# Layer-0 theta and bias columns transposed on VectorE before the first pooling, and the first in-loop key chunk pair issued whole in step 0

A Trainium2 kernel in Tile, reviewed for correctness before it was run.

## The reference

~~~python
import numpy as np
import jax
import jax.numpy as jnp
def _softmax(x, axis=-1):
    return jax.nn.softmax(x, axis=axis)
def _gelu(x):
    return jax.nn.gelu(x, approximate=True)
def _silu(x):
    return jax.nn.silu(x)
def _sigmoid(x):
    return jax.nn.sigmoid(x)
def _layernorm(x, axis=-1, eps=1e-5):
    m = jnp.mean(x, axis=axis, keepdims=True)
    v = jnp.var(x, axis=axis, keepdims=True)
    return (x - m) / jnp.sqrt(v + eps)
def _scatter_add(tgt, idx, src, axis=0):
    return tgt.at[idx].add(src)
def _segment_sum(src, seg, n):
    return jax.ops.segment_sum(src, seg, n)
kernel_name = 'mk_conv_seq_d2_conv_nhwc96_6575f0'
def setup_inputs(seed: int = 0):
    np.random.seed(seed)
    _w = jnp.asarray
    def _rec_inputs():
        import jax
        import jax.numpy as jnp
        _gk = jax.random.key(seed)
        x = -0.0001732 + 1 * jax.random.normal(jax.random.fold_in(_gk, 1), (4, 128, 96, 96), jnp.float32)
        return x
    x = _rec_inputs()
    def _L0_conv_setup():
        import jax, jax.numpy as jnp
        import numpy as np
        B, C, CI, H, W = (4, 128, 64, 96, 96)
        SS = 2
        BN_EPS = 1e-05
        def conv1x1(x, w, b):
            return jnp.einsum('bchw,oc->bohw', x, w) + b[None, :, None, None]
        def maxpool2(x):
            b, c, h, w = x.shape
            return x.reshape(b, c, h // 2, 2, w // 2, 2).max(axis=(3, 5))
        key = jax.random.key(seed)
        ks = jax.random.split(key, 12)
        s_in = 1.0 / np.sqrt(C)
        s_ci = 1.0 / np.sqrt(CI)
        return {'x': jax.random.normal(ks[0], (B, C, H, W), jnp.float32), 'g_w': jax.random.normal(ks[1], (CI, C), jnp.float32) * s_in, 'g_b': jax.random.normal(ks[2], (CI,), jnp.float32) * 0.01, 'theta_w': jax.random.normal(ks[3], (CI, C), jnp.float32) * s_in, 'theta_b': jax.random.normal(ks[4], (CI,), jnp.float32) * 0.01, 'phi_w': jax.random.normal(ks[5], (CI, C), jnp.float32) * s_in, 'phi_b': jax.random.normal(ks[6], (CI,), jnp.float32) * 0.01, 'W_w': jax.random.normal(ks[7], (C, CI), jnp.float32) * s_ci, 'W_b': jax.random.normal(ks[8], (C,), jnp.float32) * 0.01, 'bn_gamma': jax.random.normal(ks[9], (C,), jnp.float32) * 0.1 + 1.0, 'bn_beta': jax.random.normal(ks[10], (C,), jnp.float32) * 0.1, 'bn_mean': jax.random.normal(ks[11], (C,), jnp.float32) * 0.1, 'bn_var': jax.random.uniform(jax.random.fold_in(key, 99), (C,), jnp.float32, 0.5, 1.5)}
    _L0_conv_all = _L0_conv_setup()
    _L0_conv_in = {k: v for k, v in _L0_conv_all.items() if k in ('g_w', 'g_b', 'theta_w', 'theta_b', 'phi_w', 'phi_b', 'W_w', 'W_b', 'bn_gamma', 'bn_beta', 'bn_mean', 'bn_var', )}
    del _L0_conv_all
    def _L1_conv_setup():
        import jax, jax.numpy as jnp
        import numpy as np
        B, C, CI, H, W = (4, 128, 64, 96, 96)
        SS = 2
        BN_EPS = 1e-05
        def conv1x1(x, w, b):
            return jnp.einsum('bchw,oc->bohw', x, w) + b[None, :, None, None]
        def maxpool2(x):
            b, c, h, w = x.shape
            return x.reshape(b, c, h // 2, 2, w // 2, 2).max(axis=(3, 5))
        key = jax.random.key(seed)
        ks = jax.random.split(key, 12)
        s_in = 1.0 / np.sqrt(C)
        s_ci = 1.0 / np.sqrt(CI)
        return {'x': jax.random.normal(ks[0], (B, C, H, W), jnp.float32), 'g_w': jax.random.normal(ks[1], (CI, C), jnp.float32) * s_in, 'g_b': jax.random.normal(ks[2], (CI,), jnp.float32) * 0.01, 'theta_w': jax.random.normal(ks[3], (CI, C), jnp.float32) * s_in, 'theta_b': jax.random.normal(ks[4], (CI,), jnp.float32) * 0.01, 'phi_w': jax.random.normal(ks[5], (CI, C), jnp.float32) * s_in, 'phi_b': jax.random.normal(ks[6], (CI,), jnp.float32) * 0.01, 'W_w': jax.random.normal(ks[7], (C, CI), jnp.float32) * s_ci, 'W_b': jax.random.normal(ks[8], (C,), jnp.float32) * 0.01, 'bn_gamma': jax.random.normal(ks[9], (C,), jnp.float32) * 0.1 + 1.0, 'bn_beta': jax.random.normal(ks[10], (C,), jnp.float32) * 0.1, 'bn_mean': jax.random.normal(ks[11], (C,), jnp.float32) * 0.1, 'bn_var': jax.random.uniform(jax.random.fold_in(key, 99), (C,), jnp.float32, 0.5, 1.5)}
    _L1_conv_all = _L1_conv_setup()
    _L1_conv_in = {k: v for k, v in _L1_conv_all.items() if k in ('g_w', 'g_b', 'theta_w', 'theta_b', 'phi_w', 'phi_b', 'W_w', 'W_b', 'bn_gamma', 'bn_beta', 'bn_mean', 'bn_var', )}
    del _L1_conv_all
    return {
        "x": x,
        "L0_conv_g_w": _L0_conv_in["g_w"],
        "L0_conv_g_b": _L0_conv_in["g_b"],
        "L0_conv_theta_w": _L0_conv_in["theta_w"],
        "L0_conv_theta_b": _L0_conv_in["theta_b"],
        "L0_conv_phi_w": _L0_conv_in["phi_w"],
        "L0_conv_phi_b": _L0_conv_in["phi_b"],
        "L0_conv_W_w": _L0_conv_in["W_w"],
        "L0_conv_W_b": _L0_conv_in["W_b"],
        "L0_conv_bn_gamma": _L0_conv_in["bn_gamma"],
        "L0_conv_bn_beta": _L0_conv_in["bn_beta"],
        "L0_conv_bn_mean": _L0_conv_in["bn_mean"],
        "L0_conv_bn_var": _L0_conv_in["bn_var"],
        "L1_conv_g_w": _L1_conv_in["g_w"],
        "L1_conv_g_b": _L1_conv_in["g_b"],
        "L1_conv_theta_w": _L1_conv_in["theta_w"],
        "L1_conv_theta_b": _L1_conv_in["theta_b"],
        "L1_conv_phi_w": _L1_conv_in["phi_w"],
        "L1_conv_phi_b": _L1_conv_in["phi_b"],
        "L1_conv_W_w": _L1_conv_in["W_w"],
        "L1_conv_W_b": _L1_conv_in["W_b"],
        "L1_conv_bn_gamma": _L1_conv_in["bn_gamma"],
        "L1_conv_bn_beta": _L1_conv_in["bn_beta"],
        "L1_conv_bn_mean": _L1_conv_in["bn_mean"],
        "L1_conv_bn_var": _L1_conv_in["bn_var"],
    }
def reference(x, L0_conv_g_w, L0_conv_g_b, L0_conv_theta_w, L0_conv_theta_b, L0_conv_phi_w, L0_conv_phi_b, L0_conv_W_w, L0_conv_W_b, L0_conv_bn_gamma, L0_conv_bn_beta, L0_conv_bn_mean, L0_conv_bn_var, L1_conv_g_w, L1_conv_g_b, L1_conv_theta_w, L1_conv_theta_b, L1_conv_phi_w, L1_conv_phi_b, L1_conv_W_w, L1_conv_W_b, L1_conv_bn_gamma, L1_conv_bn_beta, L1_conv_bn_mean, L1_conv_bn_var):
    import jax
    import jax.numpy as jnp
    def _L0_conv_ref(x, g_w, g_b, theta_w, theta_b, phi_w, phi_b, W_w, W_b, bn_gamma, bn_beta, bn_mean, bn_var):
        import jax, jax.numpy as jnp
        import numpy as np
        B, C, CI, H, W = (4, 128, 64, 96, 96)
        SS = 2
        BN_EPS = 1e-05
        def conv1x1(x, w, b):
            return jnp.einsum('bchw,oc->bohw', x, w) + b[None, :, None, None]
        def maxpool2(x):
            b, c, h, w = x.shape
            return x.reshape(b, c, h // 2, 2, w // 2, 2).max(axis=(3, 5))
        b = x.shape[0]
        g_x = maxpool2(conv1x1(x, g_w, g_b)).reshape(b, CI, -1).transpose(0, 2, 1)
        theta_x = conv1x1(x, theta_w, theta_b).reshape(b, CI, -1).transpose(0, 2, 1)
        phi_x = maxpool2(conv1x1(x, phi_w, phi_b)).reshape(b, CI, -1)
        f = jnp.einsum('bqc,bck->bqk', theta_x, phi_x)
        attn = jax.nn.softmax(f, axis=-1)
        y = jnp.einsum('bqk,bkc->bqc', attn, g_x)
        y = y.transpose(0, 2, 1).reshape(b, CI, H, W)
        W_y = conv1x1(y, W_w, W_b)
        inv = bn_gamma * jax.lax.rsqrt(bn_var + BN_EPS)
        W_y = W_y * inv[None, :, None, None] + (bn_beta - bn_mean * inv)[None, :, None, None]
        return W_y + x
    def _L1_conv_ref(x, g_w, g_b, theta_w, theta_b, phi_w, phi_b, W_w, W_b, bn_gamma, bn_beta, bn_mean, bn_var):
        import jax, jax.numpy as jnp
        import numpy as np
        B, C, CI, H, W = (4, 128, 64, 96, 96)
        SS = 2
        BN_EPS = 1e-05
        def conv1x1(x, w, b):
            return jnp.einsum('bchw,oc->bohw', x, w) + b[None, :, None, None]
        def maxpool2(x):
            b, c, h, w = x.shape
            return x.reshape(b, c, h // 2, 2, w // 2, 2).max(axis=(3, 5))
        b = x.shape[0]
        g_x = maxpool2(conv1x1(x, g_w, g_b)).reshape(b, CI, -1).transpose(0, 2, 1)
        theta_x = conv1x1(x, theta_w, theta_b).reshape(b, CI, -1).transpose(0, 2, 1)
        phi_x = maxpool2(conv1x1(x, phi_w, phi_b)).reshape(b, CI, -1)
        f = jnp.einsum('bqc,bck->bqk', theta_x, phi_x)
        attn = jax.nn.softmax(f, axis=-1)
        y = jnp.einsum('bqk,bkc->bqc', attn, g_x)
        y = y.transpose(0, 2, 1).reshape(b, CI, H, W)
        W_y = conv1x1(y, W_w, W_b)
        inv = bn_gamma * jax.lax.rsqrt(bn_var + BN_EPS)
        W_y = W_y * inv[None, :, None, None] + (bn_beta - bn_mean * inv)[None, :, None, None]
        return W_y + x
    def _gn(v, G=32, eps=1e-5):
        B_, H_, W_, C_ = v.shape
        g = v.reshape(B_, H_, W_, G, C_ // G)
        m = jnp.mean(g, axis=(1, 2, 4), keepdims=True)
        s = jnp.var(g, axis=(1, 2, 4), keepdims=True)
        return ((g - m) / jnp.sqrt(s + eps)).reshape(v.shape)
    def _ln_c(v, eps=1e-6):
        m = jnp.mean(v, axis=-1, keepdims=True)
        s = jnp.var(v, axis=-1, keepdims=True)
        return (v - m) / jnp.sqrt(s + eps)
    def _ln_t(v, eps=1e-5):
        m = jnp.mean(v, axis=-1, keepdims=True)
        s = jnp.var(v, axis=-1, keepdims=True)
        return (v - m) / jnp.sqrt(s + eps)
    def _to_tokens(v):
        B_, H_, W_, C_ = v.shape
        return v.reshape(B_, H_ * W_, C_)
    def _from_tokens(t, like):
        return t.reshape(like.shape)
    x = _L0_conv_ref(x, L0_conv_g_w, L0_conv_g_b, L0_conv_theta_w, L0_conv_theta_b, L0_conv_phi_w, L0_conv_phi_b, L0_conv_W_w, L0_conv_W_b, L0_conv_bn_gamma, L0_conv_bn_beta, L0_conv_bn_mean, L0_conv_bn_var)
    x = _L1_conv_ref(x, L1_conv_g_w, L1_conv_g_b, L1_conv_theta_w, L1_conv_theta_b, L1_conv_phi_w, L1_conv_phi_b, L1_conv_W_w, L1_conv_W_b, L1_conv_bn_gamma, L1_conv_bn_beta, L1_conv_bn_mean, L1_conv_bn_var)
    return x
~~~

## The kernel before

This version passed the check below.

Parts that the change does not touch are left out, as marked.

~~~python
from contextlib import ExitStack
import concourse.bass as bass
import concourse.tile as tile
from concourse import mybir
from concourse.bass import ts
from concourse.masks import make_identity
from concourse._compat import with_exitstack
F32 = mybir.dt.float32
I32 = mybir.dt.int32
AF = mybir.ActivationFunctionType
ALU = mybir.AluOpType
AX = mybir.AxisListType
PSUM = bass.MemoryType.PSUM
P = 128
B, C, CI, H, W = 4, 128, 64, 96, 96
HW = H * W
NK = (H // 2) * (W // 2)
QT = 512
NQ = HW // QT
KT = 128
NKT = NK // KT
GT = 6
CC = 4 * W
MC = 384
NMC = NK // MC
BN_EPS = 1e-5
PARAMS = ["g_w", "g_b", "theta_w", "theta_b", "phi_w", "phi_b", "W_w", "W_b",
          "bn_gamma", "bn_beta", "bn_mean", "bn_var"]
PT = 2 * QT
NP = HW // PT
KB = 2
NB = NKT // KB
FIRST = 6
NU = 4
UB = 3
UN = 4 * W
UK = UN // 4
TB = NKT // 2
STEPS = (8, 9, 11, 12, 14, 17, 20, 23)
THETAS = 6
ALONE = (1, 10)
LOADS = (4, 12)
STORE = 3
DRAIN = 15
FOLDS = (8, 9, 11, 12, 15), (17, 18, 20, 21, 24)
HALVES = (11, 1)
SOON = 8
NORM, PROJECT = (1, 11), (3, 13)
PREPARE = (1, 4, 10)
SQ = 32
EXPS = 5
WARM = (5, 3)
CYCLE = 2 * NB
ORDER = ((0, 0), (1, 0), (0, 1), (2, 0), (1, 1), (3, 0), (2, 1), (3, 1))
SHIFT = 35.0
SUM_MIN, SUM_MAX = 1e-20, 1e30
@with_exitstack
def shifted_blocks(ctx: ExitStack, tc: tile.TileContext, x: bass.AP, layers, out: bass.AP, flag):
    nc = tc.nc
    const = ctx.enter_context(tc.tile_pool(name="const", bufs=1))
    prep = ctx.enter_context(tc.tile_pool(name="prep", bufs=1))
    xp = ctx.enter_context(tc.tile_pool(name="xp", bufs=3))
    kvp = ctx.enter_context(tc.tile_pool(name="kvp", bufs=2))
    work = ctx.enter_context(tc.tile_pool(name="work", bufs=2))
    rowp = ctx.enter_context(
        tc.tile_pool(name="rowp", bufs=2, space=bass.MemoryType.DRAM)
    )
    ps_sc = ctx.enter_context(tc.tile_pool(name="ps_sc", bufs=2, space=PSUM))
    ps_av = ctx.enter_context(tc.tile_pool(name="ps_av", bufs=1, space=PSUM))
    ps_misc = ctx.enter_context(tc.tile_pool(name="ps_misc", bufs=2, space=PSUM))
# ... lines 71 to 73 left out
    kept = const.tile([P, UN], F32, name="kept")
    ident, first_rows, late_rows = (kept[:, ts(i, P)] for i in range(3))
    make_identity(nc, ident)
    eps = const.tile([P, 1], F32, name="eps")
    nc.vector.memset(eps, BN_EPS)
    nshift = const.tile([P, 1], F32, name="nshift")
    nc.vector.memset(nshift, -SHIFT)
    ones = const.tile([P, CI], F32, name="ones")
    nc.vector.memset(ones, 1.0)
    notes = const.tile([P, len(ORDER) * NP + 1, 2], F32, name="notes")
    nc.vector.memset(notes, 0.0)
    stage = const.tile([P, NK], F32, name="stage")
    pooled = const.tile([P, 2, UB * UK], F32, name="pooled")
    sums = [const.tile([P, 2, UN], F32, name=f"sums_{i}") for i in range(2)]
    parts = const.tile([P, SQ], F32, name="parts")
    nc.vector.memset(parts, 1.0)
    limits = const.tile([P, 2], F32, name="limits")
    for i, limit in enumerate((SUM_MAX, 1.0 / SUM_MIN)):
        nc.vector.memset(limits[:, i : i + 1], limit)
    def new_x(b):
        return xp.tile([C, HW], F32, tag="x", name=f"x_{b}")
# ... lines 95 to 104 left out
    def transposed(src, rows, cols, name, ps=None):
        if ps is None:
            ps = ps_misc.tile([P, QT], F32, tag="misc", name=f"{name}_ps")
        nc.tensor.transpose(ps[:cols, :rows], src, ident[:rows, :rows])
        t = const.tile([cols, rows], F32, name=name)
        nc.vector.tensor_copy(t, ps[:cols, :rows])
        return t
    def turned(dst, src):
        squares = [(i, j) for i in range(src.shape[0] // SQ) for j in range(src.shape[1] // SQ)]
        def step(some):
            for i, j in some:
                nc.vector.transpose(dst[ts(j, SQ), ts(i, SQ)], src[ts(i, SQ), ts(j, SQ)])
        return [lambda n=n: step(squares[n : n + 4]) for n in range(0, len(squares), 4)]
    class Layer:
        def __init__(self, l, p):
            self.l, self.p, self.col = l, p, {}
        def load_gphi(self, engines):
            self.gphi_nat = prep.tile([2 * CI, C], F32, tag="gphi_nat", name=f"gphi_nat_{self.l}")
            for i, key in enumerate(("g", "phi")):
                engines[i].dma_start(out=self.gphi_nat[ts(i, CI), :], in_=self.p[f"{key}_w"])
        def load_theta(self, engine):
            self.theta_nat = prep.tile([CI, C], F32, tag="theta_nat", name=f"theta_nat_{self.l}")
            engine.dma_start(out=self.theta_nat, in_=self.p["theta_w"])
        def load_W(self, engine):
            self.W_nat = prep.tile([C, CI], F32, tag="W_nat", name=f"W_nat_{self.l}")
            engine.dma_start(out=self.W_nat, in_=self.p["W_w"])
            self.g_b = prep.tile([C, CI], F32, tag="g_b", name=f"g_b_{self.l}")
            engine.dma_start(out=self.g_b, in_=self.p["g_b"].partition_broadcast(C))
        def make_std(self):
            self.std = prep.tile([C, 1], F32, name=f"std_{self.l}")
            nc.scalar.activation(self.std, self.col["bn_var"], AF.Sqrt, bias=eps)
        def make_gphi(self):
            self.gphi = transposed(self.gphi_nat, 2 * CI, C, f"gphiT_{self.l}")
        def make_theta(self, ps=None):
            self.theta = transposed(self.theta_nat, CI, C, f"thetaT_{self.l}", ps=ps)
        def make_scale(self):
# ... lines 141 to 143 left out
        def steps_gphi(self):
            self.gphi = const.tile([C, 2 * CI], F32, name=f"gphiT_{self.l}")
            return turned(self.gphi, self.gphi_nat)
        def steps_mixed(self):
            low, high = slice(0, CI), slice(CI, P)
            g, phi = slice(0, CI), slice(CI, 2 * CI)
            m = self.mixed = const.tile([P, 7, CI], F32, name=f"mixed_{self.l}")
# ... lines 151 to 175 left out
        def steps_theta(self):
            self.theta = const.tile([C, CI], F32, name=f"thetaT_{self.l}")
            return turned(self.theta, self.theta_nat)
        def steps_W(self):
            self.W = const.tile([2 * CI, C], F32, name=f"WT_{self.l}")
            self.W_bn = prep.tile([C, CI], F32, tag="W_bn", name=f"W_bn_{self.l}")
            self.inv = prep.tile([C, 1], F32, name=f"inv_{self.l}")
            twice = lambda: nc.scalar.copy(self.W[CI:, :], self.W[:CI, :])
            return [self.make_scale] + turned(self.W[:CI, :], self.W_bn) + [twice, self.make_shift]
        def make_shift(self):
            nc.vector.tensor_mul(self.g_b, self.g_b, self.W_bn)
            through = prep.tile([C, 1], F32, name=f"through_{self.l}")
            nc.vector.tensor_reduce(through, self.g_b, AX.X, ALU.add)
            shift = const.tile([C, 1], F32, name=f"shift_{self.l}")
# ... lines 190 to 194 left out
            self.shift = shift
    def columns(wanted, name, engine, rows=None):
        if rows is None:
            rows = prep.tile([SQ, C], F32, name=f"rows_{name}")
        nc.vector.memset(rows, 0.0)
        for i, (w, key) in enumerate(wanted):
            n = w.p[key].shape[0]
            for h in range(C // n):
                engine.dma_start(out=rows[i : i + 1, ts(h, n)], in_=as_row(w.p[key]))
        def make(ps=None):
            if ps is None:
                cols = const.tile([C, SQ], F32, name=f"cols_{name}")
                for step in turned(cols, rows):
                    step()
            else:
                cols = transposed(rows[: len(wanted), :], len(wanted), C, f"cols_{name}", ps=ps)
            for i, (w, key) in enumerate(wanted):
                w.col[key] = cols[:, i : i + 1]
        return make
    def two_banks(name):
        return [ps_misc.tile([P, QT], F32, tag="misc", name=f"{name}_{i}") for i in range(2)]
    def crosswise(part, take):
        def half(step):
            for c in range(2):
                for i in range(2):
                    out, lhsT, rhs = part(i, ts(i ^ step, CI), c)
                    nc.tensor.matmul(out, lhsT=lhsT, rhs=rhs, start=step == 0, stop=step == 1)
        return (lambda: half(0)), (lambda: half(1)), take
    class Block:
        def __init__(self, xt, w, store, name):
            self.xt, self.w, self.store, self.name = xt, w, store, name
            self.whole, self.gphi = False, stage
        def begin_keys(self):
            name = self.name
            self.phi = kvp.tile([P, NK], F32, tag="phi", name=f"phi_{name}")
            self.gT = kvp.tile([P, NKT, CI], F32, tag="gT", name=f"gT_{name}")
            self.centre = kvp.tile([P, 1], F32, tag="centre", name=f"centre_{name}")
            if not self.whole:
                self.thetas = rowp.tile([P, HW // 2], F32, tag="thetas", name=f"thetas_{name}")
        def keys_of(self, k, c, h):
            if self.whole:
                return self.phi[ts(h, CI), ts(2 * k + c, CI)]
            plane = h if k < TB else 1 - h
            return self.planes()[ts(h, CI), plane, ts(2 * (k % TB) + c, CI)]
        def planes(self):
            return self.phi.rearrange("p (i n) -> p i n", i=2)
        def chunk(self, k, rows):
            first, height, left, width = ((0, 8, 0, 64), (8, 8, 0, 64), (0, 16, 64, 32))[k % 3]
            first += k // 3 * 16
            pixels = self.xt[rows, :].rearrange("p (h w) -> p h w", w=W)
            return pixels[:, first : first + height, left : left + width]
        def pool(self, k, ps):
            w = self.chunk(k, slice(0, CI)).shape[2] // 2
            nc.vector.tensor_reduce(
# ... lines 249 to 252 left out
            )
        def products(self, k, ps, upper=True, lower=True):
            pixels = self.chunk(k, slice(0, P))
            n = pixels.shape[1] // 2
            some = slice(0 if upper else n, 2 * n if lower else n)
            cols = slice(0 if upper else QT // 2, QT if lower else QT // 2)
            for c in range(2):
                nc.tensor.matmul(
                    ps[ts(c, CI), cols], lhsT=self.w.gphi[:, ts(c, CI)],
                    rhs=pixels[:, some, :], start=True, stop=True,
                )
        def banks(self, j):
            if j % 2 == 0:
                return two_banks(f"gphi_ps_{self.name}_{j}")
            ps = ps_sc.tile([P, PT], F32, tag="sc", name=f"gphi_ps_{self.name}_{j}")
            return [ps[:, ts(i, QT)] for i in range(2)]
        def pooled(self, j):
            pss = self.banks(j)
            for step in (self.products, self.pool):
                for i in range(2):
                    step(j * KB + i, pss[i])
        def pooled_first(self, between):
            pss = self.banks(0) + self.banks(1)
            self.products(0, pss[0])
            self.products(2, pss[2], lower=False)
            between()
            self.pool(0, pss[0])
            self.products(1, pss[1])
            self.pool(1, pss[1])
            self.products(2, pss[2], upper=False)
            self.products(3, pss[3])
            return pss[2:]
        def chunks(self, j):
            pss = two_banks(f"gphi_ps_{self.name}_{j}")
            def part(i, rows, c):
                return (
                    pss[i][ts(c, CI), :], self.w.gphi[rows, ts(c, CI)],
                    self.chunk(j * KB + i, rows),
                )
            def take():
                for i in range(2):
                    self.pool(j * KB + i, pss[i])
            return crosswise(part, take)
        def singly(self, j):
            pss = two_banks(f"gphi_ps_{self.name}_{j}")
            products = [lambda i=i: self.products(j * KB + i, pss[i]) for i in range(2)]
            pools = [lambda i=i: self.pool(j * KB + i, pss[i]) for i in range(2)]
            return products[0], pools[0], products[1], pools[1]
        def centring(self, n):
            centre, gphi = self.centre, self.gphi
            nc.vector.tensor_reduce(centre[CI:, :], gphi[CI:, : n * KT], AX.X, ALU.add)
            nc.vector.tensor_scalar(
                centre[CI:, :], centre[CI:, :], -1.0 / (n * KT), None, ALU.mult
            )
        def centred(self, keys):
            nc.scalar.activation(
                self.phi[CI:, keys], self.gphi[CI:, keys], AF.Identity, bias=self.centre[CI:, :]
# ... lines 310 to 312 left out
        def batch(self, j):
            self.centred(ts(j, KB * KT))
            self.copied(ts(j, KB * KT))
        def square(self, i, k):
            tiles = ts(i, GT)
# ... lines 318 to 322 left out
    class Unit:
        def __init__(self, blk, u):
            self.blk, self.u, self.name = blk, u, f"{blk.name}_{u}"
            self.s = stage.rearrange("p (i n) -> p i n", n=UN)
            self.opens = u % 2 == 0
            self.steps = (
                (self.shared, self.shared_sum), (self.second, self.second_sum),
                (self.third, self.third_sum), (self.fourth, self.fourth_sum),
                (self.fifth, self.fifth_sum), (self.sixth, self.sixth_sum),
# ... lines 332 to 335 left out
        def pixels(self, j, rows, u=None):
            halves = self.blk.xt[rows, :].rearrange("p (c n) -> p c n", c=2)
            return halves[:, :, ts(UB * (self.u if u is None else u) + j, UN)]
        def build(self):
            low, high = slice(0, CI), slice(CI, P)
            one, two = sums
            def load(dst, src):
                return lambda: nc.sync.dma_start(out=dst(), in_=src())
            def add(dst, src):
                return lambda: nc.gpsimd.dma_start(out=dst(), in_=src(), accum_op=ALU.add)
            def x(j, rows):
                return lambda: self.pixels(j, rows)
            def of(tile, rows):
                return lambda: tile[rows]
            following = load(of(two, low), lambda: self.pixels(0, high, self.u + 1))
            return [
                (2, load(of(two, high), x(0, low))),
# ... lines 353 to 367 left out
        def both(self, *some):
            self.pss = two_banks(f"unit_ps_{self.name}")
            self.A, self.B = (ps[:, :UN] for ps in self.pss)
            for c in range(2):
# ... lines 372 to 382 left out
        def shared_sum(self):
            nc.scalar.copy(self.s[:, 5, :], self.B)
            nc.scalar.copy(kept, self.A)
        def second(self):
            low, high = slice(0, CI), slice(CI, P)
            self.both(
# ... lines 389 to 399 left out
        def third_sum(self):
            first = self.s[:, 5, :] if self.opens else kept
            nc.vector.tensor_add(self.s[:, 5, :], first, self.A)
            nc.vector.tensor_sub(self.s[:, 2, :], self.s[:, 1, :], self.B)
            nc.vector.tensor_add(self.s[:, 3, :], self.s[:, 3, :], self.s[:, 2, :])
# ... lines 405 to 459 left out
        def put_theta(self, j, i):
            nc.sync.dma_start(out=self.blk.thetas[:, self.columns(j)], in_=self.s[:, i, :])
        def pool(self, side, j, i):
            nc.vector.tensor_reduce(
                pooled[:, side, ts(j, UK)].rearrange("p (h w) -> p h w", w=W // 2),
# ... lines 465 to 467 left out
            )
        def pools(self):
            return [
                (11, lambda: self.pool(0, 0, 5)), (13, lambda: self.pool(1, 0, 3)),
# ... lines 472 to 496 left out
    class Pair:
# ... lines 498 to 512 left out
        def load_theta(self):
            self.th = work.tile([P, QT], F32, tag="theta", name=f"theta_{self.name}", bufs=3)
            nc.sync.dma_start(out=self.th, in_=self.blk.thetas[:, ts(self.p, QT)])
        def theta_alone(self):
            pss = two_banks(f"theta_ps_{self.name}")
            def make():
                for c in range(2):
                    for r in range(2):
# ... lines 521 to 524 left out
                        )
            def take():
                self.take_theta(pss[0])
                nc.vector.tensor_add(self.th, self.th, pss[1])
            return make, take
        def take_theta(self, ps):
            self.th = work.tile([P, QT], F32, tag="theta", name=f"theta_{self.name}", bufs=3)
            nc.scalar.activation(self.th, ps, AF.Identity, bias=self.blk.w.col["theta_b"])
        def scores(self, k):
            ps = ps_sc.tile([P, PT], F32, tag="sc", name=f"sc_{self.name}_{k}")
# ... lines 535 to 540 left out
            e = work.tile([P, PT], F32, tag="exp", name=f"exp_{self.name}_{k}", bufs=EXPS)
            nc.scalar.activation(e, ps, AF.Exp, bias=nshift)
            self.es[k] = e
        def add_up(self, k):
            e = self.es[k]
            if k == 1:
                self.sum = work.tile([P, PT], F32, tag="sum", name=f"sum_{self.name}")
# ... lines 548 to 550 left out
        def values(self, k):
            if k == 0:
                self.av = ps_av.tile([P, PT], F32, tag="av", name=f"av_{self.name}")
# ... lines 554 to 561 left out
            if k == NKT - 1 and not self.last:
                self.halves = work.tile([P, PT], F32, tag="halves", name=f"halves_{self.name}")
                nc.scalar.copy(self.halves, self.av)
        def last_denominators(self):
# ... lines 566 to 568 left out
            den = ps_sc.tile([P, PT], F32, tag="sc", name="den_last_ps")[:, :n]
# ... lines 570 to 590 left out
        def folds(self):
# ... lines 592 to 594 left out
            def cross():
                self.turned = work.tile(
# ... lines 597 to 617 left out
            def turn():
# ... lines 619 to 623 left out
                both = work.tile([P, 2, SQ], F32, tag="both", name=f"both_{self.name}", bufs=1)
# ... lines 625 to 628 left out
                row = rowp.tile([2, QT], F32, tag="row", name=f"row_{self.name}")
# ... lines 630 to 642 left out
        def turn(self, h):
            if h == 0:
                self.turned = work.tile(
# ... lines 646 to 648 left out
            nc.vector.tensor_reduce(
                parts[:, ts(h, QT // SQ)],
                self.turned.rearrange("p (b k) -> p b k", k=SQ), AX.X, ALU.add,
            )
        def invert(self):
            four = late_rows[:SQ, :].rearrange("p (k q) -> p k q", q=SQ)
            both = work.tile([P, 2, SQ], F32, tag="both", name=f"both_{self.name}", bufs=1)[:SQ]
            for k in range(P // SQ):
                nc.vector.transpose(four[:, k, :], parts[ts(k, SQ), :])
            nc.vector.tensor_reduce(
                both[:, 0, :], four.rearrange("p k q -> p q k"), AX.X, ALU.add
            )
            nc.vector.reciprocal(both[:, 1, :], both[:, 0, :])
            nc.vector.tensor_reduce(notes[:SQ, self.number, :], both, AX.X, ALU.add)
            self.rc = self.halves[:, QT:]
            rows = stage[CI : CI + 4, : QT // 2]
            nc.sync.dma_start(
                out=rows.rearrange("r (b k) -> r b k", k=SQ), in_=both[:, 1, :]
            )
            for i in range(4):
# ... lines 669 to 672 left out
        def add_halves(self):
            self.y = self.halves[:, :QT]
            if self.number < late:
                nc.gpsimd.dma_start(out=self.y, in_=self.halves[:, QT:], accum_op=ALU.add)
            else:
                nc.vector.tensor_add(self.y, self.y, self.halves[:, QT:])
        def normalise(self):
            nc.vector.tensor_mul(self.y, self.y, self.rc)
        def multiply(self):
            self.pss = two_banks(f"W_ps_{self.name}")
            for c in range(2):
                for h in range(2):
# ... lines 685 to 688 left out
        def add(self):
            here = self.runs(self.blk.xt)
            if self.number < late:
# ... lines 692 to 699 left out
                )
            else:
                for h in range(2):
                    dst = here[:, h, :]
# ... lines 704 to 707 left out
        def put(self):
            if self.blk.store is not None:
                nc.sync.dma_start(out=self.runs(self.blk.store), in_=self.runs(self.blk.xt))
        def finish(self, check, result):
            n = QT // 2
            good = check()
            y = work.tile([P, PT], F32, tag="halves", name=f"halves_{self.name}")
            for i in range(2):
                rows = [slice(r, r + 1) for r in range(2)] if i == 0 else [slice(0, 2)]
                for r in rows:
                    here = [t.rearrange("p (r n) -> p r n", r=2)[:, r, ts(i, n)] for t in (y, self.av)]
                    rc = self.rc[:, ts(i, n)].unsqueeze(1).to_broadcast([P, r.stop - r.start, n])
                    nc.vector.tensor_mul(*here, rc)
            last = ps_sc.tile([P, PT], F32, tag="sc", name=f"W_ps_{self.name}")
            both = last.rearrange("p (r n) -> p r n", r=2)[:, :, :n]
            pss = [two_banks(f"W_ps_{self.name}"), [last[:, ts(h, QT)] for h in range(2)]]
            for i in range(2):
                for r in range(2):
# ... lines 726 to 746 left out
    def thetas(both):
        pss = two_banks(f"theta_ps_{both[0].name}")
        def part(i, rows, c):
            pair = both[i]
# ... lines 751 to 753 left out
            )
        def take():
            for i in range(2):
                both[i].take_theta(pss[i])
        return crosswise(part, take)
    ws = [Layer(l, p) for l, p in enumerate(layers)]
    ws[0].load_gphi((nc.scalar, nc.sync))
    xs = {0: load_x(0, 12)}
    ws[0].load_theta(nc.scalar)
    first_cols = columns(
        [(ws[0], "theta_b"), (ws[0], "bn_var"), (ws[1], "bn_var")], "first", nc.scalar,
        first_rows[:SQ, :],
    )
    nc.scalar.preload_act_table(AF.Sqrt)
    rest = ("bn_gamma", "bn_beta", "bn_mean", "W_b")
    other_cols = columns(
        [(w, key) for w in ws for key in rest] + [(ws[1], "theta_b")], "other", nc.sync
    )
    ws[0].load_W(nc.sync)
    blocks = []
    for b, l in ORDER:
        store = out[b].rearrange("c h w -> c (h w)") if l else None
        blocks.append(Block(None, ws[l], store, f"{b}_{l}"))
    def set_x(n):
        blocks[n].xt = xs[ORDER[n][0]]
    def begin(n):
        blocks[n].begin_keys()
    pairs = [Pair(blk, p, n * NP + p) for n, blk in enumerate(blocks) for p in range(NP)]
    total = len(pairs) * NB
    warm = ps_av.tile([P, PT], F32, tag="av", name="warm_ps")
    def busy(n):
        for i in range(n):
            nc.tensor.matmul(warm[:, :P], lhsT=ident, rhs=ident, start=True, stop=True)
    set_x(0)
    blocks[0].whole = True
    begin(0)
    b0 = blocks[0]
    busy(WARM[0])
    ws[0].make_gphi()
    busy(WARM[1])
    second_batch = b0.pooled_first(lambda: ws[0].make_theta(warm[:, QT:]))
    b0.centring(KB)
    b0.batch(0)
    for j in range(1, FIRST):
        if j == 1:
            for i in range(KB):
                b0.pool(KB + i, second_batch[i])
            first_cols(warm[:, :QT])
        else:
            b0.pooled(j)
        if j == 3:
            th = ps_sc.tile([P, PT], F32, tag="sc", name="theta_ps_0")[:, :QT]
            pairs[0].theta(th)
            pairs[0].take_theta(th)
        if j < FIRST - 1:
            b0.batch(j)
        if j == 1:
            for w in ws:
                w.make_std()
            nc.scalar.preload_act_table(AF.Exp)
    for k in range(KT // 32):
        b0.square(0, k)
    xs[1] = load_x(1)
    after = {8: [other_cols]}
    for i, step in enumerate(ws[0].steps_mixed()):
        after[3 + i] = after.get(3 + i, []) + [step]
    for i, step in enumerate(ws[0].steps_W()):
        after[(10, 11, 12, 13, 17)[i]] = [step]
    after[9] = [lambda: ws[1].load_gphi((nc.sync, nc.sync)), lambda: ws[1].load_theta(nc.sync)]
    after[17] += [lambda: ws[1].load_W(nc.sync)]
    steps = [lambda i=i: late_steps("gphi", i) for i in range(4)]
    steps += [lambda i=i: late_steps("theta", i) for i in range(2)]
    steps += [lambda i=i: late_steps("mixed", i) for i in range(5)]
    steps += [lambda i=i: late_steps("W", i) for i in range(5)]
    made = {}
    def late_steps(what, i):
        if i == 0:
            made[what] = getattr(ws[1], f"steps_{what}")()
        made[what][i]()
    for i, step in enumerate(steps):
        after[CYCLE + i // len(PREPARE) * CYCLE + PREPARE[i % len(PREPARE)]] = [step]
    keys = {2 * j: (0, FIRST + j) for j in range(NB - FIRST)}
    squares = {k: [(1, k)] for k in range(4)} | {5: [(2, k) for k in range(4)]}
    stages, tails = {}, {}
    def later(t, step):
        tails.setdefault(t, []).append(step)
    for n in range(1, len(blocks)):
        first = (n - 1) * NP * NB // CYCLE * CYCLE
        later(first, lambda n=n: set_x(n))
        later(first + STEPS[3], lambda n=n: begin(n))
        for u in range(NU):
            unit, cycle = Unit(blocks[n], u), first + u * CYCLE
            for i, t in enumerate(STEPS):
                if i == 0 and not unit.opens:
                    continue
                assert cycle + t not in stages
                stages[cycle + t] = (unit, i)
            for i, step in unit.build() + unit.pools():
                later(cycle + i, step)
    loads = {
        2 * CYCLE + 7 + i // 2 * CYCLE + i % 2 * 7: (2, i) for i in range(6)
    } | {
        14 * CYCLE + 14 + (i + 1) // 2 * CYCLE - i % 2 * 7: (3, i) for i in range(6)
    }
    late = len(pairs) - 2
    ends = {
        total - 3: (NKT - 8,), total - 2: (NKT - 7,), total - 1: (NKT - 6, NKT - 5),
        total: range(NKT - 4, NKT),
    }
    gone, pending = [], (None, None)
    for t in range(total + 1):
        q, s = 2 * (t // CYCLE), t % CYCLE
        even, odd = pairs[q : q + 2] if t < total else (None, None)
        first, second, take = None, *pending
        pending = (None, None)
        if t == 1:
            first, second = second, None
        unit, stage_of = stages.get(t, (None, None))
        assert unit is None or (t not in keys and second is None)
        if t in keys:
            n, i = keys[t]
            if t == 0:
                first, take, *pending = blocks[n].singly(i)
            else:
                first, *pending = blocks[n].chunks(i)
        elif unit:
            first, take = unit.steps[stage_of]
        elif t == THETAS:
            first, *pending = thetas(pairs[1:3])
        elif 0 < q < NP - 1 and s in ALONE:
            second, take = pairs[q + 1 + ALONE.index(s)].theta_alone()
        elif t == total - 1:
            second, take = even.multiply, even.add
        elif gone and s in PROJECT:
            pair = gone[PROJECT.index(s)]
            second, take = pair.multiply, pair.add
            later(t + STORE, pair.put)
        if t < total:
# ... lines 892 to 894 left out
            if s == 0 and q < late:
                for pair, at in zip((even, odd), FOLDS):
                    for i, step in zip(at, pair.folds()):
                        later(t + i, step)
            for i, at in enumerate(LOADS):
                if s == at and NP - 1 <= q < len(pairs) - 1 - i:
                    pairs[q + 1 + i].load_theta()
            if q == late and s == DRAIN:
                nc.gpsimd.drain()
            if t in loads:
                b, i = loads[t]
                if i == 0:
                    xs[b] = new_x(b)
                load_part(b, xs[b], i, 6)
        for i in range(KB):
            if t < total:
                pairs[now].scores(j * KB + i)
            if i == 0 and first:
                first()
        if second:
            second()
        if t == 1:
            take()
            take = None
        for i in range(KB):
            if t < total:
                pairs[now].add_up(j * KB + i)
            if i == 0 and take:
                take()
        if t == 0:
            b0.batch(FIRST - 1)
        if t - 1 in keys and t < NB:
            b0.batch(keys[t - 1][1])
        if t:
            before, j = divmod(t - 1, NB)
            for k in ends.get(t, range(j * KB, (j + 1) * KB)):
                pairs[before].values(k)
        if t < total:
            for i, pair in enumerate(gone):
                if s == NORM[i]:
                    pair.normalise()
            for i, pair in enumerate((even, gone[1] if gone else None)):
                if pair is None:
                    continue
                sooner = q == late and i == 0
                if sooner and s in (SOON, SOON + 1):
                    pair.turn(s - SOON)
                if s == (SOON + 2 if sooner else HALVES[i]):
                    pair.add_halves()
                if sooner and s == SOON + 2:
# ... lines 945 to 949 left out
        for i, k in squares.get(t, []):
            b0.square(i, k)
        for step in tails.pop(t, []):
            step()
        for step in after.pop(t, []):
            step()
    assert not after and not tails
    good = const.tile([P, 2], F32, name="good")
    def check():
        ps = ps_sc.tile([P, PT], F32, tag="sc", name="good_ps")[:1, :1]
# ... lines 960 to 970 left out
def general_blocks(ctx: ExitStack, tc: tile.TileContext, x: bass.AP, layers, out: bass.AP):
    nc = tc.nc
    const = ctx.enter_context(tc.tile_pool(name="const", bufs=1))
    prep = ctx.enter_context(tc.tile_pool(name="prep", bufs=2))
    xp = ctx.enter_context(tc.tile_pool(name="xp", bufs=2))
    yp = ctx.enter_context(tc.tile_pool(name="yp", bufs=1))
    kvp = ctx.enter_context(tc.tile_pool(name="kvp", bufs=2))
    work = ctx.enter_context(tc.tile_pool(name="work", bufs=3))
    ps_max = ctx.enter_context(tc.tile_pool(name="ps_max", bufs=3, space=PSUM))
    ps_sc = ctx.enter_context(tc.tile_pool(name="ps_sc", bufs=2, space=PSUM))
    ps_av = ctx.enter_context(tc.tile_pool(name="ps_av", bufs=2, space=PSUM))
    ps_misc = ctx.enter_context(tc.tile_pool(name="ps_misc", bufs=1, space=PSUM))
    ident = const.tile([P, P], F32, name="ident")
    make_identity(nc, ident)
    eps = const.tile([P, 1], F32, name="eps")
    nc.vector.memset(eps, BN_EPS)
    def load_x(b):
        xt = xp.tile([C, HW], F32, tag="x", name=f"x_{b}")
# ... lines 989 to 995 left out
    def column(src, name):
        t = const.tile([src.shape[0], 1], F32, name=name)
        nc.gpsimd.dma_start(out=t, in_=as_column(src))
        return t
    def transposed(src, rows, cols, name):
        ps = ps_misc.tile([P, QT], F32, tag="misc", name=f"{name}_ps")
        nc.tensor.transpose(ps[:cols, :rows], src, ident[:rows, :rows])
        t = const.tile([cols, rows], F32, name=name)
        nc.vector.tensor_copy(t, ps[:cols, :rows])
        return t
    def load_layer(l, p):
        w = {}
        for name, pair in (("theta", ("theta", "theta")), ("gphi", ("g", "phi"))):
            nat = prep.tile([2 * CI, C], F32, tag="wnat", name=f"{name}_nat_{l}")
            bias = const.tile([2 * CI, 1], F32, name=f"{name}_b_{l}")
# ... lines 1011 to 1020 left out
        std = const.tile([C, 1], F32, name=f"std_{l}")
        nc.scalar.activation(std, var, AF.Sqrt, bias=eps)
        inv = const.tile([C, 1], F32, name=f"inv_{l}")
        nc.vector.reciprocal(inv, std)
        nc.vector.tensor_mul(inv, inv, gamma)
        shift = const.tile([C, 1], F32, name=f"shift_{l}")
# ... lines 1027 to 1029 left out
        W_nat = prep.tile([C, CI], F32, tag="Wnat", name=f"W_nat_{l}")
        nc.gpsimd.dma_start(out=W_nat, in_=p["W_w"])
        W_bn = prep.tile([C, CI], F32, tag="Wbn", name=f"W_bn_{l}")
# ... lines 1033 to 1035 left out
    def keys_and_values(xt, w, name):
        gphi = kvp.tile([P, NK], F32, tag="gphi", name=f"gphi_{name}")
        phi1 = kvp.tile([CI + 1, NK], F32, tag="phi1", name=f"phi1_{name}")
        gT = kvp.tile([P, NKT, 2 * CI], F32, tag="gT", name=f"gT_{name}")
        nc.gpsimd.memset(phi1[CI:, :], 1.0)
        nc.gpsimd.memset(gT[:, :, CI:], 1.0)
        def pooled(r):
            ps = ps_sc.tile([P, QT], F32, tag="sc", name=f"gphi_ps_{name}_{r}")
# ... lines 1044 to 1046 left out
            full = work.tile([P, CC], F32, tag="full", name=f"full_{name}_{r}")
            nc.scalar.activation(full, ps[:, :CC], AF.Identity, bias=w["gphi_b"])
            half = work.tile([P, CC // 2], F32, tag="half", name=f"half_{name}_{r}")
# ... lines 1050 to 1057 left out
        def spread(i):
            keys = ts(i, GT * KT)
            nc.scalar.copy(phi1[:CI, keys], gphi[CI:, keys])
            ps = ps_max.tile([P, QT], F32, tag="mx", name=f"gT_ps_{name}_{i}")
# ... lines 1062 to 1076 left out
    def stage1(xt, w, phis, name):
        th = work.tile([P, QT], F32, tag="theta", name=f"theta_{name}")
        mx = work.tile([P, QT // P, NMC], F32, tag="mxs", name=f"mx_{name}")
        nm = work.tile([P, QT // P], F32, tag="nm", name=f"nm_{name}")
        def theta():
            ps = ps_misc.tile([P, QT], F32, tag="misc", name=f"theta_ps_{name}")
            nc.tensor.matmul(ps, lhsT=w["theta"], rhs=xt, start=True, stop=True)
            nc.scalar.activation(th, ps, AF.Identity, bias=w["theta_b"])
        def pair(a, c):
            pss = []
            for h in range(2):
                ps = ps_max.tile([P, QT], F32, tag="mx", name=f"max_ps_{name}_{a}_{c + h}")
# ... lines 1089 to 1102 left out
        def row():
            ps = ps_misc.tile([P, QT], F32, tag="misc", name=f"m_ps_{name}")
# ... lines 1105 to 1116 left out
    def finish(av, xt, w, dst, store, name):
        rc = work.tile([CI, QT], F32, tag="rc", name=f"rc_{name}")
        y = work.tile([CI, QT], F32, tag="y", name=f"y_{name}")
# ... lines 1120 to 1123 left out
        def project():
            ps = ps_misc.tile([P, QT], F32, tag="misc", name=f"W_ps_{name}")
# ... lines 1126 to 1134 left out
        return steps
    def run(steps):
        for s in sorted(steps):
            steps[s]()
    def stage2(th, phi1, gT, hooks, name):
        av = ps_av.tile([P, QT], F32, tag="av", name=f"av_{name}")
        es = {}
        def scores(k):
            ps = ps_sc.tile([P, QT], F32, tag="sc", name=f"sc_{name}_{k}")
# ... lines 1144 to 1146 left out
            e = work.tile([P, QT], F32, tag="exp", name=f"exp_{name}_{k}", bufs=4)
# ... lines 1148 to 1160 left out
    def block(xt, w, yt, store, name):
# ... lines 1162 to 1166 left out
        for i in range(NQ):
# ... lines 1168 to 1176 left out
            else:
                dst = work.tile([C, QT], F32, tag="out", name=f"out_{tag}")
# ... lines 1179 to 1184 left out
    for b in range(B):
        nxt = load_x(b + 1) if b + 1 < B else None
        yt = yp.tile([C, HW], F32, tag="y1", name=f"y1_{b}")
# ... lines 1188 to 1190 left out
def nonlocal_blocks(tc: tile.TileContext, x: bass.AP, layers, out: bass.AP):
    with tc.tile_pool(name="flag", bufs=1) as pool:
        flag = pool.tile([1, 1], I32, name="flag")
# ... lines 1194 to 1197 left out
_INS = ["x"] + [f"L{l}_conv_{p}" for l in range(2) for p in PARAMS]
_OUTS = [((B, C, H, W), "float32")]
def kernel(**inputs):
# ... lines 1201 to 1207 left out
    for name in _INS:
        a = _np.ascontiguousarray(inputs[name])
        arrays[f"in_{name}_dram"] = a
        args[name] = nc.dram_tensor(f"in_{name}_dram", a.shape, _mybir.dt.from_np(a.dtype), kind="ExternalInput").ap()
    outs = []
    for i, (shape, dtype) in enumerate(_OUTS):
        dt = _mybir.dt.from_np(_np.dtype(dtype))
        outs.append(nc.dram_tensor(f"out_{i}_dram", shape, dt, kind="ExternalOutput").ap())
# ... lines 1216 to 1222 left out
~~~

## The change

The prologue no longer sends the layer-0 theta weights and the first bias and variance columns through TensorE and the warm-up PSUM tile. VectorE turns them in 32x32 squares before the first pooled chunks, with an idle slice of `kept` as scratch for the columns. In the main loop, key chunks 12 and 13 are now made by the same crosswise routine as the later ones, with both halves and both pools in step 0. This removes `singly` and the special handling of step 1.

~~~diff
--- before.py
+++ after.py
@@ -200,15 +200,14 @@
         for i, (w, key) in enumerate(wanted):
             n = w.p[key].shape[0]
             for h in range(C // n):
                 engine.dma_start(out=rows[i : i + 1, ts(h, n)], in_=as_row(w.p[key]))
-        def make(ps=None):
-            if ps is None:
-                cols = const.tile([C, SQ], F32, name=f"cols_{name}")
-                for step in turned(cols, rows):
-                    step()
-            else:
-                cols = transposed(rows[: len(wanted), :], len(wanted), C, f"cols_{name}", ps=ps)
+        def make(between=None):
+            cols = const.tile([C, SQ if between is None else len(wanted)], F32, name=f"cols_{name}")
+            for step in turned(cols if between is None else between, rows):
+                step()
+            if between is not None:
+                nc.vector.tensor_copy(cols, between[:, : len(wanted)])
             for i, (w, key) in enumerate(wanted):
                 w.col[key] = cols[:, i : i + 1]
         return make
     def two_banks(name):
@@ -270,13 +269,12 @@
             pss = self.banks(j)
             for step in (self.products, self.pool):
                 for i in range(2):
                     step(j * KB + i, pss[i])
-        def pooled_first(self, between):
+        def pooled_first(self):
             pss = self.banks(0) + self.banks(1)
             self.products(0, pss[0])
             self.products(2, pss[2], lower=False)
-            between()
             self.pool(0, pss[0])
             self.products(1, pss[1])
             self.pool(1, pss[1])
             self.products(2, pss[2], upper=False)
@@ -292,13 +290,8 @@
             def take():
                 for i in range(2):
                     self.pool(j * KB + i, pss[i])
             return crosswise(part, take)
-        def singly(self, j):
-            pss = two_banks(f"gphi_ps_{self.name}_{j}")
-            products = [lambda i=i: self.products(j * KB + i, pss[i]) for i in range(2)]
-            pools = [lambda i=i: self.pool(j * KB + i, pss[i]) for i in range(2)]
-            return products[0], pools[0], products[1], pools[1]
         def centring(self, n):
             centre, gphi = self.centre, self.gphi
             nc.vector.tensor_reduce(centre[CI:, :], gphi[CI:, : n * KT], AX.X, ALU.add)
             nc.vector.tensor_scalar(
@@ -790,16 +783,18 @@
     b0 = blocks[0]
     busy(WARM[0])
     ws[0].make_gphi()
     busy(WARM[1])
-    second_batch = b0.pooled_first(lambda: ws[0].make_theta(warm[:, QT:]))
+    for step in ws[0].steps_theta():
+        step()
+    first_cols(late_rows[:, :SQ])
+    second_batch = b0.pooled_first()
     b0.centring(KB)
     b0.batch(0)
     for j in range(1, FIRST):
         if j == 1:
             for i in range(KB):
                 b0.pool(KB + i, second_batch[i])
-            first_cols(warm[:, :QT])
         else:
             b0.pooled(j)
         if j == 3:
             th = ps_sc.tile([P, PT], F32, tag="sc", name="theta_ps_0")[:, :QT]
@@ -865,16 +860,15 @@
         q, s = 2 * (t // CYCLE), t % CYCLE
         even, odd = pairs[q : q + 2] if t < total else (None, None)
         first, second, take = None, *pending
         pending = (None, None)
-        if t == 1:
-            first, second = second, None
         unit, stage_of = stages.get(t, (None, None))
         assert unit is None or (t not in keys and second is None)
         if t in keys:
             n, i = keys[t]
             if t == 0:
-                first, take, *pending = blocks[n].singly(i)
+                *steps, take = blocks[n].chunks(i)
+                first = lambda: [step() for step in steps]
             else:
                 first, *pending = blocks[n].chunks(i)
         elif unit:
             first, take = unit.steps[stage_of]
@@ -912,11 +906,8 @@
             if i == 0 and first:
                 first()
         if second:
             second()
-        if t == 1:
-            take()
-            take = None
         for i in range(KB):
             if t < total:
                 pairs[now].add_up(j * KB + i)
             if i == 0 and take:
~~~

## The check

The check is the build for the chip, then a run in the instruction-level simulator with its race detector on. The run must end, and the outputs must be finite and agree with the reference within bounds. The ways it can end:

A. it passes
B. a data race: two accesses to the same memory (SBUF, PSUM or DRAM) that nothing orders, a PSUM bank conflict among them
C. a semaphore race: a wait that different increments can meet, or an increment or clear that is not ordered with a wait and can change what the wait sees
D. deadlock or hang: instructions wait on each other for ever, whether the build finds the cycle, the simulator stops, or the run times out
E. NaN or inf turns up in an output or on the way
F. wrong values: finite, but they differ from the reference by more than the check allows
G. a read of memory that was never written or still holds another tile's data, or an access out of bounds
H. the build refuses the kernel: no space, an operand or instruction that the hardware rules do not allow, or a check of the builder such as low-precision accumulation
I. the chip stops the program with an error

## The review, before the run

**Same bank, two row tiles (least trusted).** `first = lambda: [step() for step in steps]` runs `half(0)` and `half(1)` back to back.
- `half(0)` writes bank A from rows 0–63 and bank B from rows 64–127. `half(1)` swaps them and accumulates.
- Previously a crosswise pair was split over two steps, with scores and values matmuls in between. Here nothing separates the halves.
- The issue order is (row tile, column tile, bank): 00A, 10B, 01A, 11B, 10A, 00B, 11A, 01B. The fifth matmul reuses tile 10, so it follows the second, which starts after the first. All eight stream 512 columns (8×64).
- The Trainium skill's TensorE page says matmuls start and end in program order. On that basis the first write to bank A, quadrants 0–1, is done before the fifth adds to it.
- The third and fifth may overlap briefly in bank A, but in different quadrants (2–3 against 0–1).
- A detector that treats row tiles as unordered could still object. `theta_alone` gives each row tile its own bank and adds on VectorE, which shows that the author respects this hazard.

**Accumulate bits.** `start=step == 0` clears each bank's quadrants once per column half, and `half(1)` does not clear. Column halves occupy disjoint quadrants, so no group clears another. This is safe.

**Step bookkeeping.** `chunks` returns three items, so `*steps, take` gives two halves and one take.
- `pending` stays `(None, None)`. With `keys = {0, 2, 4}`, step 1 has no first, second or take, so dropping the `t == 1` branches loses nothing.
- The lambda reads `steps` late, but it is called in the same trip and the earlier list is already consumed.
- `take` pools chunks 12 and 13 in step 0. `b0.batch(6)` runs in step 1, and scores reach keys 12 and 13 at step 6.
- Steps 2/3 and 4/5 are unchanged, and `square(2, k)` at step 5 still follows batch 8.

**PSUM slots.** sc takes 2×2 banks, av 2 and misc 2, which is 8 in all. The step-0 chunks take both misc slots. The two pools release them before step 2 needs them. `warm` is now written only by `busy`, and its slot is free before `values(0)`.

**Scratch in `kept`.** `ident` is columns 0–127, `first_rows` 128–255, and `between` 256–287.
- `rows` is [32,128] and zeroed before its DMAs, so the unused rows 3–31 are defined.
- `turned` yields squares (0,0..3) and writes `between[32j:32j+32, 0:32]` for j = 0..3. All 128 partitions are therefore written before `tensor_copy(cols, between[:, :3])`.
- The first overwrite of `kept` is `nc.scalar.copy(kept, self.A)`, no earlier than step 8. `invert` uses `late_rows` near the end. Tile tracks both.

**Theta.** `theta_nat` is [64,128]. Eight squares fill `thetaT_0` [128,64], the shape that `make_theta` gave. Layer 1 already uses this route. The reload of `theta_nat` for layer 1 comes at step 9 and waits for the transposes.

**Columns.** `cols_first` stays [128,3], as before. `other_cols()` still takes the default path with a 32-wide tile. Names are distinct, so no const slot is shared. SBUF use does not grow.

**Ordering and deadlock.** VectorE may now wait for the bias and theta DMAs before the first pool. Those DMAs are issued earlier on the ScalarE queue and of VectorE's work need at most an earlier memset, so there is no cycle. The later `make_std` and `take_theta` read columns that are set sooner than before.

**Calls.** `pooled_first()` takes no argument, and `singly` had only the one caller shown.

**Numerics.** The transposes only move fp32 values. Chunks 12 and 13 sum 64+64 channels instead of 128 at once, as chunks 14–17 already do.

A 77%, B 12%, C 1%, D 3%, E 1%, F 2%, G 2%, H 1%, I 1%.
Forecast: A

## The result

The version failed with a data race.

~~~text
PsumBankConflict: PSUM bank conflict (core 0): PE WRITE(gphi_ps_0_0_6_0_268) and the earlier PE WRITE(gphi_ps_0_0_6_0_268) both use PSUM bank 7, partitions 0-31, and nothing orders them: the earlier instruction is PE instruction #42 and engine PE is only synchronized with PE instructions through #33. PSUM collision: two Tensor Engine matmuls from different row tiles (stationary operands at SBUF partitions 0 and 64, tiling mode 64x64) write the same PSUM bank quadrant (partitions 0-63 and 0-63) without ordering. The PE array runs different row tiles of one tiling mode concurrently; on trn2 this is NRT error 1004 (PSUM_COLLISION) at 4 or more fp32 columns per matmul and silently wrong sums at 1-2 columns. Order the two with a semaphore wait, or put them on different banks. (neuron-cc's scheduler fences such pairs, in a pass concourse does not run; Tile serializes the accesses to each PSUM bank.)
Prior Instruction I-277 :  PE Matmult wait:S[DVE_49]>=34 out=[dt.float32@gphi_ps_0_0_6_0_268_set:[[512, 64], [1, 512]]] in=[dt.float32@x_0_112_set+6144:[[9216, 64], [96, 8], [1, 64]], dt.float32@gphiT_0_160_set:[[128, 64], [1, 64]]] start_tensor_calc=True stop_tensor_calc=False tile_size=(64, 64) tile_position=(0, 0) 
Current Instruction I-281 :  PE Matmult out=[dt.float32@gphi_ps_0_0_6_0_268_set:[[512, 64], [1, 512]]] in=[dt.float32@x_0_112_set+595968:[[9216, 64], [96, 8], [1, 64]], dt.float32@gphiT_0_160_set+8192:[[128, 64], [1, 64]]] start_tensor_calc=False stop_tensor_calc=True tile_size=(64, 64) tile_position=(64, 0) 
~~~

## The repair

A later version passed the same check. Against the failing version:

~~~diff
--- before.py
+++ after.py
@@ -24,19 +24,19 @@
 MC = 384
 NMC = NK // MC
 BN_EPS = 1e-5
 PARAMS = ["g_w", "g_b", "theta_w", "theta_b", "phi_w", "phi_b", "W_w", "W_b",
           "bn_gamma", "bn_beta", "bn_mean", "bn_var"]
 PT = 2 * QT
 NP = HW // PT
 KB = 2
 NB = NKT // KB
-FIRST = 6
+FIRST = 7
 NU = 4
 UB = 3
 UN = 4 * W
 UK = UN // 4
 TB = NKT // 2
 STEPS = (8, 9, 11, 12, 14, 17, 20, 23)
 THETAS = 6
 ALONE = (1, 10)
 LOADS = (4, 12)
@@ -794,26 +794,26 @@
         if j == 1:
             for i in range(KB):
                 b0.pool(KB + i, second_batch[i])
         else:
             b0.pooled(j)
         if j == 3:
             th = ps_sc.tile([P, PT], F32, tag="sc", name="theta_ps_0")[:, :QT]
             pairs[0].theta(th)
             pairs[0].take_theta(th)
+        if j >= GT // KB:
+            b0.square(0, j - GT // KB)
         if j < FIRST - 1:
             b0.batch(j)
         if j == 1:
             for w in ws:
                 w.make_std()
             nc.scalar.preload_act_table(AF.Exp)
-    for k in range(KT // 32):
-        b0.square(0, k)
     xs[1] = load_x(1)
     after = {8: [other_cols]}
     for i, step in enumerate(ws[0].steps_mixed()):
         after[3 + i] = after.get(3 + i, []) + [step]
     for i, step in enumerate(ws[0].steps_W()):
         after[(10, 11, 12, 13, 17)[i]] = [step]
     after[9] = [lambda: ws[1].load_gphi((nc.sync, nc.sync)), lambda: ws[1].load_theta(nc.sync)]
     after[17] += [lambda: ws[1].load_W(nc.sync)]
     steps = [lambda i=i: late_steps("gphi", i) for i in range(4)]
@@ -821,19 +821,19 @@
     steps += [lambda i=i: late_steps("mixed", i) for i in range(5)]
     steps += [lambda i=i: late_steps("W", i) for i in range(5)]
     made = {}
     def late_steps(what, i):
         if i == 0:
             made[what] = getattr(ws[1], f"steps_{what}")()
         made[what][i]()
     for i, step in enumerate(steps):
         after[CYCLE + i // len(PREPARE) * CYCLE + PREPARE[i % len(PREPARE)]] = [step]
-    keys = {2 * j: (0, FIRST + j) for j in range(NB - FIRST)}
+    keys = {1 + 3 * j: (0, FIRST + j) for j in range(NB - FIRST)}
     squares = {k: [(1, k)] for k in range(4)} | {5: [(2, k) for k in range(4)]}
     stages, tails = {}, {}
     def later(t, step):
         tails.setdefault(t, []).append(step)
     for n in range(1, len(blocks)):
         first = (n - 1) * NP * NB // CYCLE * CYCLE
         later(first, lambda n=n: set_x(n))
         later(first + STEPS[3], lambda n=n: begin(n))
         for u in range(NU):
@@ -859,23 +859,19 @@
     for t in range(total + 1):
         q, s = 2 * (t // CYCLE), t % CYCLE
         even, odd = pairs[q : q + 2] if t < total else (None, None)
         first, second, take = None, *pending
         pending = (None, None)
         unit, stage_of = stages.get(t, (None, None))
         assert unit is None or (t not in keys and second is None)
         if t in keys:
             n, i = keys[t]
-            if t == 0:
-                *steps, take = blocks[n].chunks(i)
-                first = lambda: [step() for step in steps]
-            else:
-                first, *pending = blocks[n].chunks(i)
+            first, *pending = blocks[n].chunks(i)
         elif unit:
             first, take = unit.steps[stage_of]
         elif t == THETAS:
             first, *pending = thetas(pairs[1:3])
         elif 0 < q < NP - 1 and s in ALONE:
             second, take = pairs[q + 1 + ALONE.index(s)].theta_alone()
         elif t == total - 1:
             second, take = even.multiply, even.add
         elif gone and s in PROJECT:
@@ -906,22 +902,22 @@
             if i == 0 and first:
                 first()
         if second:
             second()
         for i in range(KB):
             if t < total:
                 pairs[now].add_up(j * KB + i)
             if i == 0 and take:
                 take()
-        if t == 0:
+        if t == 1:
             b0.batch(FIRST - 1)
-        if t - 1 in keys and t < NB:
-            b0.batch(keys[t - 1][1])
+        if t - 2 in keys:
+            b0.batch(keys[t - 2][1])
         if t:
             before, j = divmod(t - 1, NB)
             for k in ends.get(t, range(j * KB, (j + 1) * KB)):
                 pairs[before].values(k)
         if t < total:
             for i, pair in enumerate(gone):
                 if s == NORM[i]:
                     pair.normalise()
             for i, pair in enumerate((even, gone[1] if gone else None)):
~~~

## Which parts matter

Each of these was run through the same check:

- only the part of the repair at lines 33 to 33 (from `FIRST = 6`) of the failing version: failed with a data race, as before
- only the part of the repair at lines 803 to 803 (from `if j < FIRST - 1:`) of the failing version: failed with a data race, as before
- only the part of the repair at lines 809 to 810 (from `for k in range(KT // 32):`) of the failing version: failed with a data race, as before
- only the part of the repair at lines 830 to 830 (from `keys = {2 * j: (0, FIRST + j) for j in range(NB - FIRST)}`) of the failing version: was refused by the build ("AssertionError:  /   line 1209, in kernel: nonlocal_blocks(tc, args["x"], layers, outs[0]) /   line 1185, in nonlocal_blocks: shifted_blocks(tc, x, layers, out, flag)")
- only the part of the repair at lines 868 to 872 (from `if t == 0:`) of the failing version: passed the check
- only the part of the repair at lines 915 to 918 (from `if t == 0:`) of the failing version: failed with a data race, as before

## Why

**The fault.** The cause is the new step-0 branch:

`*steps, take = blocks[n].chunks(i)`
`first = lambda: [step() for step in steps]`

`chunks` ends in `crosswise`, whose `half(step)` picks the row tile by `ts(i ^ step, CI)` and the bank by `i`. `half(0)` writes bank `i` from one 64-row half of the array, and `half(1)` adds to the same bank from the other half. The new lambda issues the two halves with nothing in between.

Counted out for step 0 (row tile, column half, bank index), the eight matmuls are:

1. `half(0)`: rows 0, c 0, bank 0
2. rows 64, c 0, bank 1
3. rows 0, c 1, bank 0
4. rows 64, c 1, bank 1
5. `half(1)`: rows 64, c 0, bank 0
6. to 8. the remaining three of `half(1)`

The first and fifth write the same bank and the same partitions 0–63 from different row tiles. The tool names this pair. I-277 and I-281 are four apart. Both write `gphi_ps_0_0_6_0_268`, the first at `tile_position=(0, 0)` with start set, the second at `(64, 0)` with stop set. The offset 6144 is row 64 times 96, where chunk 12 begins, and 595968 is 64 × 9216 + 6144, the same pixels in the upper 64 channels.

I-281 carries no wait. PE knows its own completions only through #33, while I-277 is #42. The accumulation is therefore unordered for the detector. The sixth to eighth matmuls stand in the same relation to `half(0)`, but the tool reports only the first pair.

The old `singly` used `products`, whose `lhsT=self.w.gphi[:, ts(c, CI)]` spans all 128 rows, so it had no second row tile.

**The repair.** The part at lines 868 to 872 alone passed. It uses `first, *pending = blocks[n].chunks(i)` for step 0 too, so `half(1)` runs as `second` in the next step. By the code, that supplies a real order:

- Step t issues scores, `half(0)`, scores.
- Step t+1 issues two scores, then `half(1)`.
- `ps_sc` has two slots, so the second scores of t+1 reuses the slot of the second scores of t. It must wait for that tile's Exp.
- That Exp waits for a matmul issued after `half(0)`. PE thus learns that `half(0)` is complete before it reaches `half(1)`.

This is a cure rather than a silenced check, though the order is borrowed from slot rotation and no wait is written for it. The chain is an inference: part of `scores` is left out and no wait list of a passing build is shown.

**What has nothing to do with it.** `FIRST = 7`, each of the two edits that move `square(0, …)` out of its loop, and the moved `batch` calls failed as before when applied alone. They rebalance the schedule.

The new `keys` alone was refused by the build, so it says nothing about the race. With FIRST still 6 it gives keys 1, 4 and 7, and the second half at step 8 would trip `assert unit is None or (t not in keys and second is None)`. The printed trace does not show which assertion fired.

The rest of the original change (theta and column transposes on VectorE, removal of the `t == 1` handling) is still present in the version that passed with lines 868 to 872 alone, so it is not at fault.

## On a chip

Probably harmful in kind: the Trainium skill's PSUM page reports, as measured, that matmuls of one tiling mode from different row tiles into one bank and quadrant raise error 1004 at four or more columns, and these write 512, as the tool message also says. Whether this pair, with three matmuls between, would overlap in time on a chip is not shown.

## The review in hindsight

The review found the exact place, counted the pair (first and fifth matmul) and called it least trusted, yet gave B 12% and forecast A.

The step that misled the forecast is: "On that basis the first write to bank A, quadrants 0–1, is done before the fifth adds to it." It let program-order start and end of matmuls stand in for a wait between row tiles; nothing printed shows that timing to be false on a chip, but no wait backs it. The Trainium skill's PSUM page states the duty: different row tiles may not access one bank at the same time, and software must synchronise them. A timing argument is not a semaphore, and for this pair the detector did not count issue order.

The review even wrote "A detector that treats row tiles as unordered could still object" and set it aside, although the check was said to run with a race detector.

It also noted that a crosswise pair was "split over two steps, with scores and values matmuls in between" but did not ask what those matmuls supply. Following the two `ps_sc` slots suggests it: the next step's second scores must wait on an Exp that follows a matmul issued after `half(0)`. The new lambda removes precisely that. `theta_alone`, with one bank per row tile and an add on VectorE, was cited as evidence of care and should have been read as a statement of the rule.

The items it cleared outside the step-0 branch hold up: the version with only lines 868 to 872 repaired passed with them in place. The bookkeeping of the step-0 branch itself is not in that version, so that pass does not test it.

## What to carry to other kernels

When two matmuls of one tiling mode accumulate into one PSUM bank and quadrant from different row tiles, look for a semaphore wait or an explicit drain between them that proves the first complete; issue order on TensorE does not count for the detector for such a pair. When a change brings two phases together that used to lie a step apart, ask which wait in the removed gap ordered them, including waits that came only from slot reuse. A contraction over all 128 rows in one matmul has no such pair, so replacing it by two 64-row halves that write the same bank and quadrant adds an ordering duty.
